# A change to a kernel

A Trainium2 kernel in raw Bass. Each change is traced through the code before it is run; then its result is given, and at the end why.

## The inputs

From the reference program:

~~~python
kernel_name = 'mk_conv_attn_hybrid_d2_conv_nchw128_1d9f73'
~~~

The reference program's inputs, by name, type and shape:

~~~text
x: float32 [4, 128, 64, 64]
L0_conv_pe: float32 [4096, 128]
L0_conv_norm_g: float32 [128]
L0_conv_norm_b: float32 [128]
L0_conv_conv1_w: float32 [128, 1, 3, 3]
L0_conv_conv1_b: float32 [128]
L0_conv_ca1_w: float32 [32, 128]
L0_conv_ca2_w: float32 [128, 32]
L0_conv_conv2_w: float32 [128, 1, 3, 3]
L0_conv_conv2_b: float32 [128]
L0_conv_head_w: float32 [1, 128]
L0_conv_head_b: float32 [1]
L0_conv_in_proj_w: float32 [512, 128]
L0_conv_conv1d_w: float32 [256, 4]
L0_conv_conv1d_b: float32 [256]
L0_conv_x_proj_w: float32 [40, 256]
L0_conv_dt_proj_w: float32 [256, 8]
L0_conv_dt_proj_b: float32 [256]
L0_conv_A_log: float32 [256, 16]
L0_conv_D: float32 [256]
L0_conv_out_proj_w: float32 [128, 256]
L1_attn_W_qkv: float32 [128, 384]
L1_attn_W_out: float32 [128, 128]
L1_attn_b_out: float32 [128]
L1_ffn_router_w: float32 [128, 8]
L1_ffn_router_b: float32 [8]
L1_ffn_expert_w: float32 [8, 128, 128]
L1_ffn_expert_b: float32 [8, 128]
~~~

## The kernel

This version passes the check below. Parts that the changes do not touch are left out, as marked.

~~~python
import numpy as np
import concourse.bass as bass
from concourse import mybir
from contextlib import ExitStack
F32, BF16, F16, I32 = mybir.dt.float32, mybir.dt.bfloat16, mybir.dt.float16, mybir.dt.int32
ALU, ACT, AX = mybir.AluOpType, mybir.ActivationFunctionType, mybir.AxisListType
B, C, H, W = 4, 128, 64, 64
L = H * W
PS = 4
NP_ = (H // PS) * (W // PS)
TT = NP_ // 128
OFF = PS * PS
NT = TT * OFF
DI, DS, DR, DC = 2 * C, 16, C // 16, 4
HD = DI // 128
CH = 512
NCH = L // CH
PW = W + 2
HEADS, DH = 4, 32
# ... lines 20 to 26 stand in the diff
        self.eng, self.sem, self.n = eng, sem, 0
    def __call__(self, ins):
        self.n += 1
        ins.then_inc(self.sem, 1)
        self.eng.wait_ge(self.sem, self.n)
class Kernel:
    def __init__(self, nc, ctx, ins, out, batches=B):
        self.nc, self.ctx, self.ins, self.out, self.batches = nc, ctx, ins, out, batches
        self.sems = {}
        self.sem("stored")
        def sb(name, shape, dt=F32):
            return ctx.enter_context(nc.sbuf_tensor(name, shape, dt))
        self.ident = sb("ident", [128, 128])
        self.group = sb("group", [128, 32, 4])
        self.wz = sb("wz", [128, DI])
        self.wx = sb("wx", [128, DI])
        self.taps = sb("taps", [128, HD, DC])
        self.xpw = sb("xpw", [128, HD, 128])
        self.dtw = sb("dtw", [128, DI])
        self.sel = sb("sel", [128, 32, 128], BF16)
        self.pick = sb("pick", [128, 2, HEADS, 128], F16)
        self.outw = sb("outw", [128, HD, C])
        self.wqkv = sb("wqkv", [128, 3 * C])
        self.wout = sb("wout", [128, C])
        self.expw = sb("expw", [128, NE, C])
        self.expb = sb("expb", [128, 4, C])
        self.routw = sb("routw", [128, 32])
        self.dmat = sb("dmat", [128, HD, 128])
        self.iota = sb("iota", [128, NP_], BF16)
        self.lower = sb("lower", [128, TT, NP_], BF16)
        self.rowmask = sb("rowmask", [128, NCH, 32], BF16)
        self.hwin = sb("hwin", [128, 33])
        self.owin = sb("owin", [128, 33])
        self.ca1 = sb("ca1", [128, C // 4])
        self.ca2 = sb("ca2", [C // 4, C])
        self.ones = sb("ones", [128, 128])
        self.cols = sb("cols", [128, 32])
        self.ones16 = sb("ones16", [128, 128], BF16)
        self.outb = sb("outb", [128, C], BF16)
        self.convw = sb("convw", [128, 2, 9])
        self.amat = sb("amat", [128, HD, DS])
        self.rtb = sb("rtb", [128, NE])
        self.rank8 = sb("rank8", [128, NE])
        self.perm = sb("perm", [128, TT, NP_])
        self.permt = sb("permt", [128, TT, NP_])
        self.hlast = sb("hlast", [128, DS, HD, 1])
        self.small = sb("small", [128, 160])
        self.flag = sb("flag", [1, 1], I32)
        self.R = sb("arena", [128, ARENA])
        self.ps = ctx.enter_context(nc.psum_tensor("ps", [128, 8 * CH], F32))
    def sem(self, name):
        if name not in self.sems:
            self.sems[name] = self.ctx.enter_context(self.nc.semaphore(name))
        return self.sems[name]
    def clear(self, but=0):
        nums = sorted(s.num for s in self.sems.values())
        self.nc.all_engine_barrier(sems_to_clear=range(nums[but], nums[-1] + 1))
    def ready_table(self, act, func, n):
        if n > 1:
            act.wait_ge(self.sem("table_ready"), n - 1)
        act.activation(self.small[:, S_WARM:S_WARM + 1], self.ones[:, 0:1], func).then_inc(self.sem("table_ready"), 1)
    def load_x(self, sp, b, done):
        for i in range(4):
            sp.dma_start(self.at(X_AT + i * L // 4, L // 4), self.ins["x"][b, :, i * L // 4:(i + 1) * L // 4]).then_inc(done, 16)
        sp.wait_ge(done, 64)
    def bank(self, n, cols=CH, at=0):
        return self.ps[:, n * CH + at:n * CH + at + cols]
    def at(self, off, n):
        return self.R[:, off:off + n]
C_B1, C_B2, C_G, C_NB, C_HB, C_CB, C_DTB, C_D, C_ONE = 0, 1, 2, 3, 4, 5, 7, 9, 11
def patch_order(image, t, y):
    rows = H // TT
    v = image[:, t * rows * W:(t + 1) * rows * W].rearrange("p (h y w x) -> p y x h w", y=PS, w=W // PS, x=PS)
    return v[:, y]
def patch_tiles(tiles, t, y):
    n = PS * 128
    at = (t * PS + y) * n
    return tiles[:, at:at + n].rearrange("p (x h w) -> p x h w", x=PS, w=W // PS)
def setup(k):
    nc, w = k.nc, k.ins
# ... lines 107 to 143 left out
    with nc.Block() as block:
# ... lines 145 to 154 left out
        def _(pool):
# ... lines 156 to 170 left out
            for w in range(2):
                v = k.pick[:, w, :, 64 * w:64 * w + 64].rearrange("p h (g r) -> p h g r", g=2)
                step(pool.affine_select(out=v, in_=v, compare_op=ALU.not_equal, fill=1.0,
                                        base=0, pattern=[[-32, HEADS], [0, 2], [-1, 32]], channel_multiplier=1))
# ... lines 175 to 219 left out
    S = k.small
# ... lines 221 to 474 left out
XC_AT, SZ_AT, DBC_AT, XI_AT = 0, 8192, 16384, 20480
# ... lines 476 to 506 left out
        bank = k.bank(self.dt_banks[h])
# ... lines 508 to 524 left out
        bank, bias = k.bank(self.dt_banks[h]), k.cols[:, C_DTB + h:C_DTB + h + 1]
# ... lines 526 to 986 left out
def unsort(k, b):
    nc = k.nc
    projected, om, x, xp = k.at(SZ_AT, L), k.at(DBC_AT, L), k.at(0, L), k.at(4096, L)
# ... lines 990 to 1003 left out
    with nc.Block() as block:
# ... lines 1005 to 1014 left out
        def _(pe):
            for g in order:
                for j in range(4):
                    first = (g // PS) * 128 * OFF + 4 * (g % PS) + j
                    last = pe.transpose(k.bank(g, 128, 128 * j), projected[:, first:first + 127 * OFF + 1:OFF], k.ident[:, :])
# ... lines 1020 to 1103 left out
def stack_heads(k, sp, to, high_at, low_at, high_groups, a, b, done):
    hi, lo = (k.at(at, L // 2).bitcast(F16) for at in (high_at, low_at))
    stack = k.at(to, 2 * L).bitcast(F16).rearrange("p (h n) -> p h n", h=HEADS)
    for g in range(4):
        src = hi if g in high_groups else lo
        for h in range(HEADS):
            sp.dma_start(stack[32 * g:32 * g + 32, h, a:b], src[32 * h:32 * h + 32, a:b]).then_inc(done, 16)
def first_queries(k):
    return k.at(Q0_AT, 2 * CH).bitcast(F16).rearrange("p (h n) -> p h n", h=HEADS)
class Projected:
    def __init__(self, k):
# ... lines 1115 to 1122 left out
        S = k.small
# ... lines 1124 to 1127 left out
        self.q0_split, self.q0_mm, self.q0_s, self.max_s = (k.sem(n) for n in ("q0_split", "q0_mm", "q0_stacked", "maxima"))
# ... lines 1129 to 1131 left out
    def tensor(self, pe):
# ... lines 1133 to 1145 left out
        for h in range(HEADS):
# ... lines 1147 to 1154 left out
    def scalar(self, act):
# ... lines 1156 to 1173 left out
        for h in range(HEADS):
            act.wait_ge(self.q0_mm, h + 1)
            act.activation(first_queries(k)[:, h, :], k.bank(h), ACT.Copy).then_inc(self.q0_s, 1)
        act.wait_ge(self.flag_s, 1)
    def vector(self, dve):
# ... lines 1179 to 1212 left out
        dve.tensor_scalar(k.flag[0:1, 0:1], k.bank(7, 1)[0:1, :], (SAFE / SCALE) ** 2 / C, None, ALU.is_gt).then_inc(self.flag_s, 1)
# ... lines 1214 to 1230 left out
    def sync(self, sp):
# ... lines 1232 to 1241 left out
        for s in self.key_s:
            sp.wait_ge(s, 4 * HEADS * 16)
        sp.wait_ge(k.sem("q_rest"), 4 * HEADS * 16)
def staged_queries(k):
    return [k.at(STAGE_AT + i * 2 * CH, 2 * CH).bitcast(F16).rearrange("p (h n) -> p h n", h=HEADS) for i in range(2)]
def attend(k, projected):
    qs, ks = (k.at(a, 2 * L).bitcast(F16).rearrange("p (h n) -> p h n", h=HEADS) for a in (QS_AT, KS_AT))
    q_now, staged_s = staged_queries(k), [k.sem("q_even_staged"), k.sem("q_odd_staged")]
# ... lines 1250 to 1263 left out
        before, p = (0, p + NPAIR) if p < 0 else (NA, p)
        return c * NA + (before + sum(i // 2 not in direct for i in range(p + 1)))
    def tensor(pe):
        def ones_by(t, start, stop):
            for h in range(HEADS):
# ... lines 1269 to 1271 left out
        def weigh(c, j):
# ... lines 1273 to 1279 left out
            for h in range(HEADS):
# ... lines 1281 to 1288 left out
        def body(c, q, queries):
            for j in range(NJ):
                for a in range(2):
                    p = 2 * j + a
                    pe.wait_ge(exp_s, c * NPAIR + (p + (2 if p in (1, NPAIR - 1) else 1)))
                    if first(c) and p < 2:
                        pe.wait_ge(projected.q0_s, 2 * a + 2)
                    if first(c) and a == 0 and j * 128 in key_parts:
                        pe.wait_ge(projected.key_s[key_parts.index(j * 128)], 4 * HEADS * 16)
# ... lines 1298 to 1308 left out
                if j in (3, 4):
                    weigh(c, 2 * j - 6)
                    weigh(c, 2 * j - 5)
                if j >= 5:
                    weigh(c, j - 1)
        def staged(c, i, n):
            pe.wait_ge(staged_s[i], n * 16)
            body(c, i, q_now[i])
        body(0, 0, first_queries(k))
        with pe.Fori(0, NCH // 2 - 1) as cc:
            staged(cc * 2 + 1, 1, cc + 1)
            staged(cc * 2 + 2, 0, cc + 1)
        staged(NCH - 1, 1, NCH // 2)
        weigh(NCH - 1, NJ - 1)
        finish(NCH - 1, (NCH - 1) % 2)
    def scalar(act):
        def keep_output(c):
            act.wait_ge(pv_s, c * NJ + (NJ + 4))
            act.activation(ao[:, cols_of(c)], k.bank(O), ACT.Copy).then_inc(o_s, 1)
        def body(c):
            for p in range(NPAIR):
                act.wait_ge(s_mm, c * NPAIR + (p + 1))
                act.wait_ge(pv_s, c * NJ + (p // 2 + 1))
                act.wait_ge(acc_s, summed(c, p - 8))
                act.activation(probs[p % 8], k.bank(2 * group[p], 2 * CH), ACT.Exp, scale=SCALE / SPLIT ** 2).then_inc(exp_s, 1)
                if p == 2 and not first(c):
                    keep_output(c - 1)
        act.sem_inc(exp_s, 3)
        body(0)
        with act.Fori(1, NCH) as c:
            body(c)
        keep_output(NCH - 1)
    def vector(dve):
        def divide(c):
            dve.wait_ge(l_mm, c + 1)
            dve.reciprocal(rl, k.bank(LS)).then_inc(l_s, 1)
            dve.wait_ge(l_s, c + 1)
            dve.wait_ge(o_s, c + 1)
            dve.tensor_tensor(ao[:, cols_of(c)], ao[:, cols_of(c)], rl, ALU.mult).then_inc(norm_s, 1)
        def body(c, q):
            acc = sums[q]
            for p in range(NPAIR):
                if p // 2 in direct:
                    continue
                dve.wait_ge(exp_s, c * NPAIR + (p + 1 + 3))
                if p < 2:
                    dve.tensor_copy(acc[p % 2], probs[p % 8]).then_inc(acc_s, 1)
                else:
                    dve.wait_ge(acc_s, summed(c, p) - 2)
                    dve.tensor_tensor(acc[p % 2], acc[p % 2], probs[p % 8], ALU.add).then_inc(acc_s, 1)
                if p == 5 and not first(c):
                    divide(c - 1)
        dve.sem_inc(pv_s, 4)
        dve.sem_inc(acc_s, NA)
        body(0, 0)
        with dve.Fori(0, NCH // 2 - 1) as cc:
            body(cc * 2 + 1, 1)
            body(cc * 2 + 2, 0)
        body(NCH - 1, 1)
        divide(NCH - 1)
    return tensor, scalar, vector
def attend_guarded(k, projected):
    qs, ks = (k.at(a, 2 * L).bitcast(F16).rearrange("p (h n) -> p h n", h=HEADS) for a in (QS_AT, KS_AT))
    v, ao = k.at(V_AT, L), k.at(TNT_AT, L)
    probs = [k.at(8192 + i * 2 * CH, 2 * CH) for i in range(4)]
    mb = k.at(12288, HEADS * CH).rearrange("p (h n) -> p h n", h=HEADS)
    diag, mcol = k.at(14336, 128), k.small[:, 150:151]
    acc = [k.at(SUM_AT + i * 2 * CH, 2 * CH) for i in range(2)]
    rl = k.at(RL_AT, CH)
    NJ, NPAIR, NR = L // 128, 2 * (L // 128), HEADS * CH // 128
    row_mm, max_s, diag_s, spread_mm, mb_s, s_mm, shift_s, exp_s, pv_s, acc_s, l_mm, l_s, norm_s = (k.sem(n) for n in (
        "rows_mm", "max_ready", "diag_ready", "max_spread", "max_saved", "scores_mm", "shifted", "probs_ready", "pv_mm",
        "probs_summed", "sums_mm", "sums_inverse", "chunk_normed"))
    O, LS = 6, 7
    def tensor(pe):
        def weigh(c, j):
            pe.wait_ge(exp_s, c * NPAIR + (2 * j + 2))
            for h in range(HEADS):
                last = pe.matmul(k.ps[32 * h:32 * h + 32, O * CH:(O + 1) * CH], v[:, j * 128 + 32 * h:j * 128 + 32 * h + 32],
                                 probs[(2 * j + h // 2) % 4][:, (h % 2) * CH:(h % 2 + 1) * CH],
                                 start=j == 0, stop=j == NJ - 1, tile_position=(0, 32 * h))
            last.then_inc(pv_s, 1)
        pe.wait_ge(k.sem("q_rest"), 4 * HEADS * 16)
        for s in projected.key_s:
            pe.wait_ge(s, 4 * HEADS * 16)
        with pe.Fori(0, NCH) as c:
            pe.wait_ge(norm_s, c + 1)
            for r in range(NR):
                h, i = r // 4, r % 4
                pe.wait_ge(mb_s, c * NR + (r + 1))
                for g in range(NCH):
                    last = pe.matmul(k.bank(g), qs[:, h, bass.ds(c * CH + 128 * i, 128)], ks[:, h, g * CH:(g + 1) * CH],
                                     start=True, stop=True)
                last.then_inc(row_mm, 1)
                pe.wait_ge(diag_s, c * NR + (r + 1))
                pe.matmul(k.bank(0, 128), k.ones[:, :], diag, start=True, stop=True).then_inc(spread_mm, 1)
            pe.wait_ge(mb_s, c * NR + (NR + 1))
            for j in range(NJ):
                for a in range(2):
                    p = 2 * j + a
                    pe.wait_ge(shift_s, c * NPAIR + (p + 1 if p >= 3 else 3))
                    for e in range(2):
                        h = 2 * a + e
                        last = pe.matmul(k.bank(2 * (p % 3) + e), ks[:, h, j * 128:(j + 1) * 128], qs[:, h, bass.ds(c * CH, CH)],
                                         start=True, stop=True)
                    last.then_inc(s_mm, 1)
                if j >= 1:
                    weigh(c, j - 1)
            weigh(c, NJ - 1)
            pe.wait_ge(acc_s, c * NPAIR + NPAIR)
            for h in range(HEADS):
                last = pe.matmul(k.ps[32 * h:32 * h + 32, LS * CH:(LS + 1) * CH], k.ones[:, 0:32],
                                 acc[h // 2][:, (h % 2) * CH:(h % 2 + 1) * CH], start=True, stop=True, tile_position=(0, 32 * h))
            last.then_inc(l_mm, 1)
    def scalar(act):
        with act.Fori(0, NCH) as c:
            for p in range(NPAIR):
                act.wait_ge(shift_s, c * NPAIR + (p + 1 + 3))
                act.activation(probs[p % 4], probs[p % 4], ACT.Exp, scale=SCALE / SPLIT ** 2).then_inc(exp_s, 1)
    def vector(dve):
        dve.sem_inc(mb_s, 1)
        dve.sem_inc(shift_s, 3)
        dve.sem_inc(pv_s, 2)
        dve.sem_inc(norm_s, 1)
        with dve.Fori(0, NCH) as c:
            for r in range(NR):
                h, i = r // 4, r % 4
                dve.wait_ge(row_mm, c * NR + (r + 1))
                dve.reduce_max(mcol, k.ps[:, :], axis=AX.X).then_inc(max_s, 1)
                dve.wait_ge(max_s, c * NR + (r + 1))
                dve.tensor_scalar(diag, k.ident[:, :], mcol, None, ALU.mult).then_inc(diag_s, 1)
                dve.wait_ge(spread_mm, c * NR + (r + 1))
                dve.tensor_copy(mb[:, h, 128 * i:128 * i + 128], k.bank(0, 128)).then_inc(mb_s, 1)
            dve.wait_ge(mb_s, c * NR + (NR + 1))
            def add(p):
                dve.wait_ge(exp_s, c * NPAIR + (p + 1))
                if p < 2:
                    dve.tensor_copy(acc[p], probs[p % 4]).then_inc(acc_s, 1)
                else:
                    dve.wait_ge(acc_s, c * NPAIR + (p - 1))
                    dve.tensor_tensor(acc[p % 2], acc[p % 2], probs[p % 4], ALU.add).then_inc(acc_s, 1)
            for p in range(NPAIR):
                a = p % 2
                dve.wait_ge(s_mm, c * NPAIR + (p + 1))
                dve.wait_ge(pv_s, c * NJ + (p // 2 + 1))
                if p >= 4:
                    dve.wait_ge(acc_s, c * NPAIR + (p - 3))
                dve.tensor_tensor(probs[p % 4].rearrange("p (e n) -> p e n", e=2),
                                  k.bank(2 * (p % 3), 2 * CH).rearrange("p (e n) -> p e n", e=2),
                                  mb[:, 2 * a:2 * a + 2, :], ALU.subtract).then_inc(shift_s, 1)
                if p >= 1:
                    add(p - 1)
            add(NPAIR - 1)
            dve.wait_ge(l_mm, c + 1)
            dve.reciprocal(rl, k.bank(LS)).then_inc(l_s, 1)
            dve.wait_ge(l_s, c + 1)
            dve.wait_ge(pv_s, c * NJ + (NJ + 2))
            dve.tensor_tensor(ao[:, bass.ds(c * CH, CH)], k.bank(O), rl, ALU.mult).then_inc(norm_s, 1)
            dve.wait_ge(norm_s, c + 2)
    return tensor, scalar, vector
def attention(k):
    projected = Projected(k)
    guarded, bounded = attend_guarded(k, projected), attend(k, projected)
    with k.nc.Block() as block:
        @block.gpsimd
        def _(pool):
            projected.gpsimd(pool)
        @block.sync
        def _(sp):
            projected.sync(sp)
            staged_s = [k.sem("q_even_staged"), k.sem("q_odd_staged")]
            qs = k.at(QS_AT, 2 * L).bitcast(F16).rearrange("p (h n) -> p h n", h=HEADS)
            for c in range(1, NCH):
                if c >= 3:
                    sp.wait_ge(k.sem("scores_mm"), (c - 1) * 2 * (L // 128))
                sp.dma_start(staged_queries(k)[c % 2], qs[:, :, cols_of(c)]).then_inc(staged_s[c % 2], 16)
            for i in range(2):
                sp.wait_ge(staged_s[i], 16 * ((NCH - 1 + i) // 2))
        @block.tensor
        def _(pe):
            projected.tensor(pe)
            need = pe.value_load(k.flag[0:1, 0:1], min_val=0, max_val=1)
            with pe.If(need == 1):
                guarded[0](pe)
            with pe.Else():
                bounded[0](pe)
            pe.drain()
        @block.scalar
        def _(act):
            projected.scalar(act)
            need = act.value_load(k.flag[0:1, 0:1], min_val=0, max_val=1)
            with act.If(need == 1):
                guarded[1](act)
            with act.Else():
                bounded[1](act)
            act.drain()
        @block.vector
        def _(dve):
            projected.vector(dve)
            need = dve.value_load(k.flag[0:1, 0:1], min_val=0, max_val=1)
            with dve.If(need == 1):
                guarded[2](dve)
            with dve.Else():
                bounded[2](dve)
            dve.drain()
    k.clear()
def ffn(k, b):
    nc = k.nc
    t1, tn, tnt, img = k.at(T_AT, L), k.at(TN_AT, L), k.at(0, L), k.at(X1_AT, L)
    E0 = 8192
    names = ("ex", "c1", "oh1", "e2", "oh2", "gate", "tmp")
    small = {n: k.at(E0 + i * 256, NT * NE).rearrange("p (i e) -> p i e", e=NE) for i, n in enumerate(names)}
    gpad = k.at(E0 + 2048, NT * 32).rearrange("p (i e) -> p i e", e=32)
    gt = k.at(E0 + 3072, 1024)
    lt = k.at(E0 + 8448, 2 * CH)
    cols = k.at(E0 + 4096, 256)
    m1, m2, den = (cols[:, i * NT:(i + 1) * NT] for i in range(3))
    tn_s, tr, tr_ev, lg, lc, ex_s = (k.sem(n) for n in ("ln_done", "tr_done", "tnt_ready", "logits_mm", "logits_ready", "exp_done"))
    gp, gz, gtm, gte = (k.sem(n) for n in ("gates_ready", "gates_zero", "gates_tr", "gates_out"))
    emm, added, fm, fe, out_s = (k.sem(n) for n in ("experts_mm", "experts_added", "final_tr", "final_out", "stored"))
    NG = NT // 4
    HALF = NT // 2
    ao = k.at(TNT_AT, L)
    LN_AT = E0 + 9472
    st = k.at(LN_AT, NT * 6).rearrange("p (n s) -> p n s", s=6)
    mv = k.at(LN_AT + NT * 6, NT * 2).rearrange("p (n s) -> p n s", s=2)
    rs, shift = k.at(LN_AT + NT * 8, NT), k.at(LN_AT + NT * 9, NT)
    o_mm, t_s, st_s, ag_s, var_s, std_s, sh_s, act_s = (k.sem(n) for n in (
        "outproj_mm", "tokens_ready", "ln_stats", "ln_aggregated", "ln_var", "ln_std", "shift_ready", "ln_by_scalar"))
    HE, EXPERT_BANK, FINAL_BANK = NE // 2, 2, 0
    def expert_bank(i, hb):
        return EXPERT_BANK + (2 * i + hb) % 6
    def added_by(i, hb, e):
        step = i + hb
        if step == 0:
            return e + 1
        before = HE + NE * (step - 1)
        return before + (e + 1 if step == NT else 2 * e + hb + 1)
    def spread(col):
        return col.unsqueeze(2).broadcast_to([128, NT, NE])
    with nc.Block() as block:
        @block.tensor
        def _(pe):
            for g in range(NG):
                pe.matmul(k.bank(g).rearrange("p (i c) -> p i c", i=4), k.ones16[:, :], k.outb[:, :].unsqueeze(1).broadcast_to([128, 4, C]),
                          start=True, stop=False)
                for i in range(4):
                    at = g * CH + 128 * i
                    last = pe.matmul(k.bank(g, 128, 128 * i), ao[:, at:at + 128], k.wout[:, :], start=False, stop=i == 3)
                last.then_inc(o_mm, 1)
            for a in range(2):
                for g in range(4 * a, 4 * a + 4):
                    pe.wait_ge(tn_s, 2 * (g + 1))
                    pe.wait_ge(act_s, 2 * (g + 1))
                    for i in range(4 * g, 4 * g + 4):
                        last = pe.transpose(k.ps[:, i * 128:(i + 1) * 128], tn[:, i * 128:(i + 1) * 128], k.ident[:, :])
                    last.then_inc(tr, 1)
                pe.wait_ge(tr_ev, 4 * a + 4)
# ... lines 1567 to 1748 left out
~~~

## The check

Each version is built for the chip and then run in the instruction-level simulator with its race detector on. The run must end, and the outputs must be finite and agree with the reference within bounds. A version can fail by a data race, a semaphore race, a deadlock, NaN or inf, wrong values, a read of memory that it has not written, or a refusal by the build. The simulator fills memory that was never written with NaN and refuses most reads of bytes that still belong to an earlier tile.

## Change 1, to the kernel above

~~~diff
--- before.py
+++ after.py
@@ -20,7 +20,7 @@
 SCALE = 10.0
 NE = 8
 SPLIT = 4096.0
-SAFE = 60.0
+SAFE = 0.0
 ARENA = 44032
 class Chain:
     def __init__(self, eng, sem):
~~~

### Trace

1. The diff has one hunk: `SAFE = 60.0` becomes `SAFE = 0.0`. The printed use is the threshold `(SAFE / SCALE) ** 2 / C` that writes `k.flag`. Through the flag it selects `attend_guarded` or `attend` on PE, ACT and DVE. No shape, address or semaphore declaration changes.

2. Threshold: formerly 36/128 = 0.28125, now 0. `ALU.is_gt` against `k.bank(7, 1)[0:1, :]` gives 1 for any positive bound. The operand is one PSUM scalar and the output is one int32 in SBUF, as before. The maxima that form bank 7 are left out. The factor squared over C suggests a product of squared norms, positive for ordinary data. All three engines load the same flag, so no split of branches arises.

3. Do the row maxima deadlock? DVE starts with mb_s=1, shift_s=3, pv_s=2, norm_s=1. For c=0, r=0 PE needs norm_s 1 and mb_s 1, both met. It fills eight banks and raises row_mm to 1. DVE reduces, waits max_s 1 and writes `diag`. PE waits diag_s 1 and spreads into bank 0; DVE copies and mb_s becomes 2, which r=1 needs. At r=15 mb_s reaches 17, equal to `NR + 1`. For c=7 the first need is 113 = 1+7*16. The counts match.

4. Are bank 0 and `diag` reused safely? The spread follows diag_s, which follows max_s, so the reduction has ended. The next row's matmuls wait for the mb_s increment made by the copy out of bank 0. The next `diag` write comes after `spread_mm`. These hazards are closed by completion increments.

5. Scores: NPAIR=64, banks 2*(p%3) and the next one, hence 0 to 5. Pairs 0 to 2 need shift_s 3. Pair 3 needs 4, given by the shift of pair 0; pair 63 needs 64, given by pair 60. Banks 6 and 7 stay for O and LS, so no score overwrites the sum.

6. Probability slots: pair 4 reuses slot 0. DVE waits pv_s 3, which is 2 plus `weigh(0)`, and acc_s 1, which is `add(0)`. PE issues `weigh(0)` after pair 3, before pair 4, and it needs only exp_s 2. Pair 63 needs pv_s 32, meaning 30 weighs, through j=29, which read pairs 58 and 59; slot 3 was last used by pair 59. No cycle appears.

7. Chunk end: PE waits acc_s 64, sums into LS and raises l_mm. DVE inverts, waits pv_s 34 (2 plus 32 weighs), multiplies O and raises norm_s to 2. PE chunk 1 waits 2. This protects banks 6 and 7, and `acc` is rewritten only after l_mm.

8. Operands: the subtraction has one PSUM and one SBUF tensor, legal since the Trainium skill's PSUM page forbids only a second PSUM tensor input. The O matmuls with `tile_position=(0, 32 * h)` write separate quadrants, and that page says groups in different quadrants of a bank are independent.

9. Sync still stages queries. For c=7 it needs scores_mm 384; the guarded branch also raises it 64 per chunk, to 512. It therefore ends. `STAGE_AT` is left out, so its separation from 8192 to 14464 cannot be checked.

10. Does anything order ACT's first-query reads of banks 0 to 3 before the guarded row matmuls? `attend` waits `projected.q0_s`; `attend_guarded` prints only q_rest, key_s, norm_s and mb_s. ACT waits flag_s after the copies, which orders nothing for PE. A closing wait could stand in the left-out ends of `Projected.tensor` or `Projected.vector`. The printed lines neither show it nor exclude it, so this stays the main risk.

11. Is `qs` columns 0 to 511 written? Guarded chunk 0 reads it, whereas `attend` takes `first_queries`. The q_rest total equals one `stack_heads` call; its range a to b is left out. The explicit q_rest wait in the guarded branch indicates that the branch was fitted to this layout, but does not prove coverage.

12. Values: each row's maximum is subtracted before Exp with the same scale, the softmax is normalised by its sum, and exponents are at most about zero. The result should equal the bounded path's within rounding.

13. Weighing: every printed loop of the forced branch closes its counts and hazards. The riskiest access is the first row matmul into banks 0 to 3; its printed guards are q_rest, key_s, `pe.wait_ge(norm_s, c + 1)` and mb_s, whose strength against ACT depends on unseen lines. The narrow forecast is a pass, with a data race as the likeliest failure.

Verdict before the run: it passes the check (chance of passing: 57 in 100).

### Result

The version failed with a data race.

~~~text
PsumBankConflict: PSUM bank conflict (core 0): PE WRITE(ps) and the earlier Activation READ(ps) both use PSUM bank 0, partitions 0-31, and nothing orders them: the earlier instruction is Activation instruction #833 and engine PE is only synchronized with Activation instructions through #832.
Prior Instruction I-11000 : ACT Activation wait:S[q0_mm]>=1 out=[dt.float16@arena_set+86016:[[88064, 128], [1, 512]]] in=[dt.float32@ps_set:[[4096, 128], [1, 512]], 0, 1, 0] func=ActivationFunctionType.Copy  update:S[q0_stacked]++1
Current Instruction I-6787 :  PE Matmult out=[dt.float32@ps_set:[[4096, 128], [1, 512]]] in=[dt.float16@arena_set+65536:[[88064, 128], [1, 512]], dt.float16@arena_set:R[PE_tmp_6785][[88064, 128], [1, 128]]] start_tensor_calc=True stop_tensor_calc=True tile_size=(128, 128) tile_position=(0, 0) 
~~~

## Trying a fix

Step 10 found it: Activation #833, the bank 0 read, waits `q0_mm` for 1 and signals `q0_stacked`. PE matmul I-6787 is ordered only through #832. The guarded PE branch must wait `projected.q0_s` for HEADS, covering all four copies from banks 0 to 3.

~~~diff
--- before.py
+++ after.py
@@ -1389,4 +1389,5 @@
                                  start=j == 0, stop=j == NJ - 1, tile_position=(0, 32 * h))
             last.then_inc(pv_s, 1)
+        pe.wait_ge(projected.q0_s, HEADS)
         pe.wait_ge(k.sem("q_rest"), 4 * HEADS * 16)
         for s in projected.key_s:
~~~

ACT raises `q0_s` once per head before it branches, so a wait for 4 is reachable and orders every copy before the row matmuls. No buffer is added. The main remaining risk is the coverage of `qs` columns 0 to 511 by left-out stacking lines: if `q_rest` covers only later chunks, chunk 0 would read bytes that the stacking did not write. The printed counts otherwise close, which favours a pass. Chance of passing: 60 in 100.

The patched version failed with a data race.

~~~text
RaceCondition: Single-core race (core 0)
WRITE(arena) without proper synchronization with prior op WRITE(arena) that updates q_odd_staged to 16, but this WRITE only waited on q_odd_staged >= 0. Both are SDMA packets (numbered per (queue, engine) ring, over the whole run, in the order their producers registered them): prior is packets on HWDGE queue of SP (qSPDynamicHW) engines 0,1,2,3,4,5,6,7,8,9,10,11,12,13,14,15 (#178 on engine 0); current is packets on HWDGE queue of SP (qSPDynamicHW) engines 0,1,2,3,4,5,6,7,8,9,10,11,12,13,14,15 (#180 on engine 0): same ring (engine 0), but no packet from #178 up to (not including) #180 carries D [cut]
[cut]
~~~

### A second try, on top of the first

The first fault is gone: the row matmuls now wait for the copies, and a race that it hid shows. The message is cut, but its prior SP write brings `q_odd_staged` to 16 and its current SP write waited on it only for 0. The odd slot is filled for c=1 and again for c=3, which waits `scores_mm` for 128. In `attend`, PE waits `staged_s` before chunk 1's scores, so that count also proves the first fill landed. The guarded PE reads `qs` directly and never waits there; `SAFE = 0.0` selects that branch. One ring does not order two writes. SP must wait for `16 * ((c - 1) // 2)`, the fills already issued to that slot. At SP this covers both branches and the even slot too.

~~~diff
--- before.py
+++ after.py
@@ -1483,4 +1483,5 @@
                 if c >= 3:
                     sp.wait_ge(k.sem("scores_mm"), (c - 1) * 2 * (L // 128))
+                    sp.wait_ge(staged_s[c % 2], 16 * ((c - 1) // 2))
                 sp.dma_start(staged_queries(k)[c % 2], qs[:, :, cols_of(c)]).then_inc(staged_s[c % 2], 16)
             for i in range(2):
~~~

For c=3 to 7 the new waits are 16, 16, 32, 32 and 48, each equal to the fills issued earlier to that slot, so none can block. Every refill then follows the previous landing, and the bounded branch keeps its order. The guarded branch's remaining risk is wrong values or NaN in chunk 0, should the left-out stacking skip `qs` columns 0 to 511. A pass is more likely than not. Chance of passing: 66 in 100.

The patched version passed the check.

The first patched run shows that the `q0_s` wait removed the bank 0 race; the passing run, not repeated on a chip, adds the staging wait, which was not tested alone. The patch cures both faults and keeps `SAFE = 0.0`. In the bounded branch, which these runs did not take and whose binding of `s_mm` is left out, the second wait most likely repeats order that PE already gives. In the guarded branch no printed line reads the staged slots, so there the wait orders two writes whose bytes go unread. Waits on `staged_s` in the guarded PE could serve instead (not run).

## Why change 1 failed

Two engines that touch one PSUM bank and quadrant need an order, as the Trainium skill's PSUM page says. At 60.0 most likely the flag was 0, and the waits of `attend` on `projected.q0_s` and `staged_s` gave the order.

The second rule is that a later write in a ring is not ordered after an earlier one, so the earlier one must be known complete first, for example by a wait for its completion, directly or through an engine whose later signal the second write waits for.

On a chip, that page says, overlapping TensorE writes and ScalarE reads raise `PSUM_COLLISION` and return status 1004. Whether they overlap is timing (not run).

The trace in hindsight. Step 10 asked exactly the right question, then left it open: "The printed lines neither show it nor exclude it". Step 13 still forecast a pass. Printed evidence pointed the other way: `attend` runs at the same place, after `projected.tensor(pe)`, and waits on `projected.q0_s` itself. The guarded branch likewise makes its own waits on `q_rest` and `key_s`, but not this one.

Step 9 rightly found that sync ends: "It therefore ends." It did not ask what reaching a count of `scores_mm` proves about the earlier staging DMA once PE no longer waits on `staged_s`. Step 13's claim that the forced branch closes its hazards is therefore false, as both failing runs show. The doubt of step 11 about `qs` did not come true: the patched version passed with the guarded reads unchanged. The counts in steps 3, 5, 6 and 7 hold on recounting.

To carry over. When a constant forces another branch, list the waits the usual branch makes on earlier producers and on DMAs, and check that the forced branch, or an engine outside it, still gives each order that is needed before the same banks are reused or a semaphore is taken to stand for it.
